# A change to a kernel

A Trainium2 kernel in raw Bass. Each change is traced through the code before it is run; then its result is given, and at the end why.

## The inputs

The reference program's inputs, by name, type and shape:

~~~text
x: float32 [1, 48, 128, 128]
L0_conv_qkv_w: float32 [144, 48]
L0_conv_dw_w: float32 [144, 1, 3, 3]
L0_conv_proj_w: float32 [48, 48]
L0_conv_temperature: float32 [1, 1, 1]
L1_conv_w_in: float32 [288, 48]
L1_conv_w_dw: float32 [288, 1, 3, 3]
L1_conv_fft_mask: float32 [288, 1, 1, 8, 5]
L1_conv_w_out: float32 [48, 144]
L2_conv_A_log: float32 [192, 192]
L2_conv_D_param: float32 [192]
L2_conv_W_B: float32 [192, 192]
L2_conv_b_B: float32 [192]
L2_conv_W_C: float32 [192, 192]
L2_conv_b_C: float32 [192]
L2_conv_W_dt: float32 [192, 192]
L2_conv_b_dt: float32 [192]
L3_conv_w1_off: float32 [48, 48, 3, 3]
L3_conv_b1_off: float32 [48]
L3_conv_w2_off: float32 [4, 48, 1, 1]
L3_conv_b2_off: float32 [4]
L3_conv_w1_mod: float32 [48, 48, 3, 3]
L3_conv_b1_mod: float32 [48]
L3_conv_w2_mod: float32 [48, 48, 1, 1]
L3_conv_b2_mod: float32 [48]
~~~

## The kernel

This version passes the check below. Parts that the changes do not touch are left out, as marked.

~~~python
import numpy as np
from contextlib import ExitStack
import concourse.bass as bass
from concourse import mybir
F32 = mybir.dt.float32
BF16 = mybir.dt.bfloat16
F16 = mybir.dt.float16
I32 = mybir.dt.int32
U32 = mybir.dt.uint32
ALU = mybir.AluOpType
ACT = mybir.ActivationFunctionType
AX = mybir.AxisListType
ds = bass.ds
C = 48
H = W = 128
NPIX = H * W
LO = slice(0, C)
HI = slice(64, 64 + C)
SPAN = 64 + C
GUARD_BELOW = 7
ROWS = 1 + H + GUARD_BELOW
BLK = 512
P = 128
class Names:
# ... lines 25 to 30 left out
    def sem(self, name):
        return self.nc.alloc_semaphore(f"{self.tag}_{name}")
class NormSemaphores:
    def __init__(self, nc):
        n = Names(nc, None, "gn")
        self.stats, self.aggregated, self.group_mean, self.moments, self.group_var = (
            n.sem(s) for s in ("stats", "aggregated", "group_mean", "moments", "group_var"))
# ... lines 38 to 44 stand in the diff
        st = n.sb("stats", [P, nst, 6]) if stats_ready is None else stats_ready
        mv = n.sb("mean_var", [P, 2])
        dev = n.sb("dev", [P, 2])
        w = n.sb("work", [P, 8])
        avg = n.ps("avg", [SPAN, 2])
        stats, aggregated, group_mean, moments, group_var = (
            sems.stats, sems.aggregated, sems.group_mean, sems.moments, sems.group_var)
        step, root, normalised = sems.step, sems.root, sems.normalised
        u = sems.normed
        steps, written = u * 9, sems.written * 4
        sems.normed += 1
        counted = sems.counted
        sems.counted += int(stats_ready is None)
        sems.written += int(write_normalised)
        block = ctx.enter_context(nc.Block())
        quarters = [slice(W + k * NPIX // 4, W + (k + 1) * NPIX // 4) for k in range(4)]
        mean, rstd, shift = w[HI, 0:1], norm[HI, 0:1], norm[HI, 1:2]
        var, sd, t = w[HI, 1:2], w[HI, 2:3], w[HI, 3:4]
        @block.vector
        def _(dve):
            if stats_ready is None:
                with dve.Fori(0, nst) as i:
                    nc.vector.bn_stats(st[HI, ds(i, 1), :].rearrange("p a b -> p (a b)"),
                                       image[HI, ds(i * BLK + W, BLK)]).then_inc(stats, 1)
                dve.wait_ge(stats, (counted + 1) * nst)
# ... lines 70 to 93 left out
            if write_normalised:
                for px in quarters[:2]:
                    nc.vector.tensor_scalar(image[LO, px], image[HI, px], rstd, shift,
                                            ALU.mult, ALU.add).then_inc(normalised, 1)
                dve.wait_ge(normalised, written + 4)
        if beside_sync is not None:
            block.sync(beside_sync)
        if beside_pool is not None:
            block.gpsimd(beside_pool)
        @block.tensor
        def _(pe):
            pe.wait_ge(aggregated, u + 1)
            nc.tensor.matmul(avg[:, 0:1], gmean[HI, :], mv[HI, 0:1], start=True, stop=True).then_inc(group_mean, 1)
            pe.wait_ge(moments, u + 1)
# ... lines 108 to 115 stand in the diff
                    nc.scalar.activation(image[LO, px], image[HI, px], ACT.Identity, bias=shift,
                                         scale=rstd).then_inc(normalised, 1)
def wait_past(eng, sem, value):
    if not isinstance(value, int) or value > 0:
        eng.wait_ge(sem, value)
def conv_taps():
    return [(0, 0)] + [(dy, dx) for dy in (-1, 0, 1) for dx in (-1, 0, 1) if (dy, dx) != (0, 0)]
def conv3x3_split(nc, psum, w_split, x_split, row0, signal):
    taps = conv_taps()
    for k, (dy, dx) in enumerate(taps):
        tap = 3 * (dy + 1) + dx + 1
        rows = x_split[0:SPAN, ds((row0 + dy) * W, 4 * W)].rearrange("c (r w) -> c r w", w=W)
        o0, o1 = max(0, -dx), W - max(0, dx)
        for half in range(2):
            ins = nc.tensor.matmul(psum[:, :, o0:o1], w_split[half][:, tap, :], rows[:, :, o0 + dx:o1 + dx],
# ... lines 131 to 140 left out
KQUARTER = NPIX // 4
# ... lines 142 to 157 left out
QUARTERS = [slice(W + k * NPIX // 4, W + (k + 1) * NPIX // 4) for k in range(4)]
def attention_layer(nc, image, gmean, norm, sems, ident, d, stats):
    with ExitStack() as layer:
# ... lines 161 to 166 left out
        with ExitStack() as front:
# ... lines 168 to 174 left out
            group_norm(nc, "gn0", image, gmean, norm, sems, False, stats_ready=stats)
            project_qkv(nc, image, norm, ident, halves, values, x_split, qk_split, v_split, ones, least)
        attend(nc, image, halves, values, out_w, bound, temp, stats)
def load_and_prepare(nc, image, ident, d, x_split, qk_split, v_split, ones, least, stats, out_w, bound, temp):
    with ExitStack() as ctx:
# ... lines 180 to 186 left out
        scale = n.sb("scale", [P, 2 * C + 8])
        ps_s = n.ps("ps_s", [P, 4 * C])
        loaded, proj_loaded, cleared, padded, prepared = (n.sem(s) for s in (
            "loaded", "proj_loaded", "cleared", "padded", "prepared"))
        image_loaded = [n.sem(f"image_loaded{k}") for k in range(4)]
        multiplied, absolute, summed, v_sum, made, split_made, copied, zeroed, counted = (n.sem(s) for s in (
# ... lines 193 to 197 left out
        block = ctx.enter_context(nc.Block())
        @block.sync
        def _(sp):
            sp.dma_start(w1[:, :], d["qkv_w"]).then_inc(loaded, 16)
            sp.dma_start(dw[:, :, :], d["dw_w"].partition_broadcast(C)).then_inc(loaded, 16)
            sp.dma_start(temp[:, :], d["temperature"].partition_broadcast(P)).then_inc(loaded, 16)
            for k in range(4):
                px = slice(k * NPIX // 4, (k + 1) * NPIX // 4)
                sp.dma_start(image[HI, QUARTERS[k]], d["x"][:, px]).then_inc(image_loaded[k], 16)
            sp.wait_ge(prepared, 1)
            sp.dma_start(out_w[LO, HI], d["proj_w"]).then_inc(proj_loaded, 16)
            sp.dma_start(out_w[HI, HI], d["proj_w"]).then_inc(proj_loaded, 16)
            sp.wait_ge(loaded, 48)
            sp.wait_ge(proj_loaded, 32)
        @block.gpsimd
        def _(pool):
# ... lines 214 to 229 left out
            for g, (split, cols) in enumerate(((qk_split, LO), (qk_split, HI), (v_split, LO))):
                src = w[:, :, g * C:(g + 1) * C]
# ... lines 232 to 242 left out
        def _(pe):
            pe.wait_ge(summed, 8)
            pe.wait_ge(prepared, 8)
            nc.tensor.matmul(ps_s[0:SPAN, 0:3 * C], all_ones[:, :], w_abs[:, :], start=True, stop=True).then_inc(v_sum, 1)
            for part in (LO, HI):
                nc.tensor.matmul(ps_s[part, 3 * C:3 * C + 1], w_abs[:, 2 * C:3 * C], all_ones[:, 0:1],
                                 start=True, stop=True).then_inc(v_sum, 1)
        @block.scalar
        def _(act):
            act.wait_ge(multiplied, 1)
            nc.scalar.activation(w_abs9[:, :, :], w[:, :, :], ACT.Abs).then_inc(absolute, 1)
            act.wait_ge(padded, 2)
            nc.scalar.copy(image[32:64, W:(1 + H) * W].rearrange("p (h w) -> p h w", w=W),
                           image[32:64, 0:W].unsqueeze(1).broadcast_to([32, H, W])).then_inc(zeroed, 1)
            for g, (split, cols) in enumerate(((qk_split, LO), (qk_split, HI), (v_split, LO))):
                act.wait_ge(split_made, 2 * g + 2)
                for half in range(2):
                    nc.scalar.copy(split[half][HI, :, cols], split[half][LO, :, cols]).then_inc(copied, 1)
            act.wait_ge(zeroed, 1)
            act.wait_ge(copied, 6)
# ... lines 263 to 328 left out
def project_qkv(nc, image, norm, ident, halves, values, x_split, qk_split, v_split, ones, least):
    with ExitStack() as ctx:
# ... lines 331 to 343 left out
        cleared, x_high, lowered_dve, lowered_act, x_low = (n.sem(s) for s in (
            "cleared", "x_high", "lowered_dve", "lowered_act", "x_low"))
# ... lines 346 to 350 left out
        block = ctx.enter_context(nc.Block())
# ... lines 352 to 355 left out
        def _(sp):
            with sp.Fori(0, nblk) as i:
                px = ds(i * BLK, BLK)
                sp.wait_ge(hi_ready, i + 1)
                for side, place in ((0, 0), (0, 1), (1, 0), (1, 2)):
                    sp.dma_start(halves[side, place * C:(place + 1) * C, px],
                                 hi[(LO, HI)[side], :]).then_inc(q_stored, 16)
                sp.wait_ge(lo_ready, i + 1)
                for side, place in ((0, 2), (1, 1)):
                    sp.dma_start(halves[side, place * C:(place + 1) * C, px],
                                 lo[(LO, HI)[side], :]).then_inc(q_stored, 16)
            sp.wait_ge(q_stored, 96 * nblk)
        @block.gpsimd
        def _(pool):
            pool.wait_ge(lowered_dve, 1)
            nc.gpsimd.memset(values[:, :, :], 0.0).then_inc(cleared, 1)
            pool.wait_ge(cleared, 1)
            nc.gpsimd.memset(values[:, :, V_ONE:V_ONE + 1], 1.0).then_inc(cleared, 1)
            pool.wait_ge(cleared, 2)
# ... lines 375 to 453 left out
        def _(act):
            def split_high(k):
                nc.scalar.activation(x_split[LO, QUARTERS[k]], image[HI, QUARTERS[k]], ACT.Identity, bias=shift,
                                     scale=rstd).then_inc(x_high, 1)
            def lower(k):
                nc.scalar.activation(image[LO, QUARTERS[k]], image[HI, QUARTERS[k]], ACT.Identity, bias=shift,
                                     scale=rstd).then_inc(lowered_act, 1)
# ... lines 461 to 463 left out
            def rows(i, s, j, first=False):
# ... lines 465 to 488 left out
def attend(nc, image, halves, values, out_w, bound, temp, stats):
    with ExitStack() as ctx:
# ... lines 491 to 503 left out
        projected, inverted, divided, added, counted = (n.sem(s) for s in (
            "projected", "inverted", "divided", "added", "counted"))
        block = ctx.enter_context(nc.Block())
# ... lines 507 to 516 left out
        def _(sp):
            def load_queries(b, slot):
                px = ds(b * BLK, BLK)
                for r in range(4):
                    load_rows(sp, queries[:, slot, :, :], r, q_rows[:, px], q_loaded[slot])
            def load_keys(piece):
                cols = slice(piece * KCOLS, (piece + 1) * KCOLS)
                for r in range(4):
                    px = slice(r * KQUARTER + cols.start, r * KQUARTER + cols.stop)
                    load_rows(sp, keys[:, :, cols], r, k_rows[:, px], k_loaded[piece])
            for piece in range(KPIECES):
                load_keys(piece)
            load_queries(1, 1)
            with sp.Fori(1, NQB // 2) as pair:
                for slot in range(2):
                    sp.wait_ge(scores_ready, (pair * 2 + slot - 1) * UNITS)
                    load_queries(pair * 2 + slot, slot)
        @block.gpsimd
        def _(pool):
            with pool.Fori(0, NQB) as b:
                pool.wait_ge(divided, (b + 1) * PIECES)
                pool.nop(nofuse=True)
                px = ds(b * BLK + W, BLK)
                nc.gpsimd.tensor_tensor(image[HI, px], image[HI, px], rden[HI, :], ALU.add).then_inc(added, 1)
            pool.wait_ge(added, NQB)
# ... lines 542 to 592 left out
        def _(act):
            def copy_sums(b):
                act.wait_ge(used, (b + 1) * UNITS)
                wait_past(act, projected, b)
                nc.scalar.copy(sums_sb[:, :], sums[:, b % 2, :]).then_inc(sums_copied, 1)
            for r in range(4):
                load_rows(act, queries[:, 0, :, :], r, q_rows[:, 0:BLK], q_loaded[0])
            for u in range(ALL_UNITS):
                act.wait_ge(scores_ready, u + 1)
                wait_past(act, used, u + 1 - RING)
                nc.scalar.activation(prob[:, u % RING, :], scores[:, u % SLOTS_S, :], ACT.Exp, bias=bound[:, 0:1],
                                     scale=temp[:, 0:1]).then_inc(prob_ready, 1)
                if u >= UNITS and u % UNITS == RING:
                    copy_sums(u // UNITS - 1)
            copy_sums(NQB - 1)
        @block.vector
        def _(dve):
# ... lines 610 to 614 left out
            def invert(b, piece):
                dve.wait_ge(projected, b + 1)
                wait_past(dve, added, b)
# ... lines 618 to 623 left out
            def count(b):
                dve.wait_ge(added, b + 1)
                nc.vector.bn_stats(stats[HI, b, :], image[HI, b * BLK + W:(b + 1) * BLK + W]).then_inc(counted, 1)
# ... lines 627 to 642 left out
PATCH = 8
HALF = PATCH // 2
HID = 3 * C
REST = HID - P
MIX = 2 * P + 32 + REST
NPR = H // PATCH
SLAB = PATCH + 2
WP = W + 2
TAPS = 9
PLACES = 6
HALOS = 4
GELUS = 3
PE_ROWS = 6
# ... lines 656 to 662 stand in the diff
        fwd = n.sb("fwd", [P, P])
        inv = n.sb("inv", [P, P])
        mask = n.sb("mask", [P, MIX])
        mask2 = n.sb("mask2", [P, MIX])
        dwa = n.sb("dwa", [P, TAPS])
        dwb = n.sb("dwb", [P, TAPS])
        dwc = n.sb("dwc", [SPAN, TAPS])
        diag = n.sb("diag", [P, TAPS, P])
        w_oa = n.sb("w_oa", [P, C])
        w_oc = n.sb("w_oc", [P, SPAN])
        staged_x = n.sb("staged_x", [C, 2 * PATCH, PATCH, PATCH // 2])[:, :, :, :].rearrange("c a b e -> c (a b e)")
        x_t = n.sb("x_t", [P, 4, C])
        spec = n.sb("spec", [SPAN, 4, P])
        ym = n.sb("ym", [P, 4, MIX])
        slab_a = n.sb("slab_a", [P, 2, SLAB, WP])
        slab_b = n.sb("slab_b", [P, 2, SLAB, WP])
        slab_c = n.sb("slab_c", [SPAN, 2, HALF + 2, WP])
        gate_a = n.sb("gate_a", [P, 2 * BLK])
        gate_c = n.sb("gate_c", [P, BLK])
# ... lines 682 to 688 stand in the diff
        conv_a, tap_a, tap_b, tap_c, gelu_a, gelu_c, gated, product, added, counted = (
# ... lines 690 to 728 stand in the diff
        ps_d = n.ps("ps_d", [P, BLK])
        ps_m = n.ps("ps_m", [P, BLK])
# ... lines 731 to 736 stand in the diff
                for t in taps:
                    if t == 0:
                        pe.wait_ge(placed, k * PLACES + 4)
                        pe.wait_ge(halo, k * HALOS + 1)
                        wait_past(pe, gelu_a, GELUS * k - 1)
                    for out, row0, nrow in ((ps_d, 0, HALF), (ps_m, HALF, PE_ROWS - HALF)):
                        src = slab_a[:, ph, t // 3 + row0:t // 3 + row0 + nrow, t % 3:t % 3 + W]
                        last = nc.tensor.matmul(out[:, 0:nrow * W].rearrange("c (r w) -> c r w", w=W), diag[:, t, :], src,
                                                start=t == 0, stop=t == TAPS - 1)
                    if t == TAPS - 1:
                        last.then_inc(conv_a, 1)
            def output(k, halves=2, ncol=BLK):
                pe.wait_ge(gated, 2 * k + 2)
                wait_past(pe, added, 2 * k)
                m = 64 * (halves - 1) + C
                nc.tensor.matmul(ps_o[0:m, 0:ncol], w_oc[:, 0:m], gate_c[:, 0:ncol], start=True, stop=False)
# ... lines 753 to 756 left out
            def transform(r, hf, ph, conv, out):
# ... lines 758 to 791 left out
                rows_of = inv[:, :].rearrange("k (p y x) -> k p y x", y=PATCH, x=PATCH)
# ... lines 793 to 803 left out
            iteration(1, 1, out=False)
            with pe.Fori(1, NPR // 2) as i:
                for ph in range(2):
                    iteration(i * 2 + ph, ph)
            depthwise(NPR - 1, 1, range(TAPS))
# ... lines 809 to 815 stand in the diff
                                        start=t == 0, stop=t == TAPS - 1)
            last.then_inc(conv_a, 1)
            output(NPR, 1, W)
        @block.scalar
        def _(act):
            def stage(r, hf):
                q = r * 2 + hf
                wait_past(act, turned, q)
                src = image[HI, ds(r * (PATCH * W) + W, PATCH * W)].rearrange(
                    "c (y p x) -> c p y x", y=PATCH, x=PATCH)[:, 8 * hf:8 * hf + 8]
                dst = staged_x.rearrange("c (p y x) -> c p y x", y=PATCH, x=PATCH)
                nc.scalar.activation(dst, src, ACT.Identity, bias=norm[HI, 1:2], scale=norm[HI, 0:1]).then_inc(staged, 1)
            def convolved(k):
                wait_past(act, conv_a, k + 1)
                wait_past(act, tap_a, (k + 1) * TAPS)
            def halos(r, ph):
                act.wait_ge(placed, r * PLACES)
                convolved(r - 2)
                nc.scalar.copy(slab_a[:, ph, 0:2, :], slab_a[:, 1 - ph, SLAB - 2:SLAB, :]).then_inc(halo, 1)
                wait_past(act, tap_b, (r - 1) * TAPS)
                nc.scalar.copy(slab_b[:, ph, 0:2, :], slab_b[:, 1 - ph, SLAB - 2:SLAB, :]).then_inc(halo, 1)
                wait_past(act, tap_c, (r - 1) * TAPS)
                nc.scalar.copy(slab_c[upper, ph, 0:2, :], slab_c[lower, 1 - ph, HALF:HALF + 2, :]).then_inc(halo, 1)
            def place(r, hf, ph, b):
# ... lines 840 to 843 left out
                if b < 2:
                    slab = (slab_a, slab_b)[b]
                    dst = slab[:, ph, 2:SLAB, columns].rearrange("c y (p x) -> c y p x", x=PATCH)
                    src = ps_i[:, use % 2, :].rearrange("c (p y x) -> c y p x", y=PATCH, x=PATCH)
                else:
                    dst = slab_c[:, ph, 2:HALF + 2, columns].rearrange("c y (p x) -> c y p x", x=PATCH)
                    src = ps_i[0:SPAN, use % 2, 0:BLK // 2].rearrange("c (p y x) -> c y p x", y=HALF, x=PATCH)
                nc.scalar.copy(dst, src).then_inc(placed, 1)
            def join(r, ph):
                act.wait_ge(placed, r * PLACES + PLACES)
                nc.scalar.copy(slab_c[lower, ph, 0:2, :], slab_c[upper, ph, HALF:HALF + 2, :]).then_inc(halo, 1)
# ... lines 855 to 859 left out
            def gelus_dve(k, ph):
                act.wait_ge(tap_a, k * TAPS + TAPS)
# ... lines 862 to 865 left out
            def gelus_c(k, ph, bases=(0, 64), ncol=BLK):
                act.wait_ge(tap_c, k * TAPS + TAPS)
# ... lines 868 to 872 left out
            def transform(r, hf, ph, conv=True, out=True, follow=True):
# ... lines 874 to 883 left out
                nc.scalar.copy(spec[LO, :, :], ps_x[:, :, :]).then_inc(spectrum_copied, 1)
# ... lines 885 to 891 left out
                if hf == 0:
                    wait_past(act, tap_b, (r - 1) * TAPS)
                place(r, hf, ph, 1)
                if hf == 0:
                    wait_past(act, tap_c, (r - 1) * TAPS)
# ... lines 897 to 921 left out
        def _(dve):
            def tap(sem, acc, slab, w, k, t, ph, row0, nrow):
                if t > 0:
                    dve.wait_ge(sem, k * TAPS + t)
                src = slab[:, ph, row0 + t // 3:row0 + t // 3 + nrow, t % 3:t % 3 + W]
# ... lines 927 to 932 left out
                ins.then_inc(sem, 1)
# ... lines 934 to 950 left out
            def gates(k, ph, ncol=2 * BLK):
                dve.wait_ge(gelu_a, GELUS * k + (GELUS if ncol > BLK else 1))
                dve.wait_ge(tap_b, k * TAPS + TAPS)
# ... lines 954 to 956 left out
                dve.wait_ge(tap_c, k * TAPS + TAPS)
# ... lines 958 to 960 left out
            def add(k, hh, ncol=BLK):
                dve.wait_ge(product, k + 1)
                px = ds(k * (PATCH * W) + hh * BLK, ncol)
                nc.vector.tensor_tensor(image[HI, px], ps_o[64 * hh:64 * hh + C, 0:ncol], image[HI, px],
                                        ALU.add).then_inc(added, 1)
            def count(j):
                dve.wait_ge(added, j + 2)
                nc.vector.bn_stats(stats[HI, ds(j, 1), :].rearrange("c a b -> c (a b)"),
                                   image[HI, ds(j * BLK + W, BLK)]).then_inc(counted, 1)
            def mix(r, hf):
                q = r * 2 + hf
                for t in range(4):
# ... lines 973 to 975 left out
                    nc.vector.tensor_tensor(ym[:, t, :], ps_y[:, t % 2, 0:MIX], mask[:, :], ALU.mult).then_inc(masked, 1)
# ... lines 977 to 1005 left out
            with dve.Fori(2, NPR // 2) as i:
                for ph in range(2):
                    iteration(i * 2 + ph, ph)
            for t in range(TAPS):
                taps(NPR - 1, 1, t)
            for k in (NPR - 2, NPR - 1):
                gates(k, k % 2)
                for hh in range(2):
                    add(k, hh)
                    count(k * 2 + hh - 1)
# ... lines 1016 to 1022 stand in the diff
            gates(NPR, 0, W)
            add(NPR, 0, W)
            count(2 * NPR - 1)
            dve.wait_ge(counted, 2 * NPR)
WIN = 2
D = C * WIN * WIN
D1 = D - P
NT = H // WIN
L = NT * NT
HALF_D = D // 2
GD = 6
NG = D // GD
CH = 1024
NCH = L // CH
SLOTS = GD + GD // 2
STEPS = SLOTS * NCH
TB = 32
UNIT = GD * TB
UNITS_Y = CH // P
# ... lines 1042 to 1060 stand in the diff
        w_dt = n.sb("w_dt", [SPAN, WIN, D])
        w_u = n.sb("w_u", [SPAN, WIN, D])
        bias_bc = n.sb("bias_bc", [P, 4])
        bias_dt = n.sb("bias_dt", [HALF_D, 2])
        bias_neg = n.sb("bias_neg", [HALF_D, 2])
        bias_two = n.sb("bias_two", [HALF_D, 2])
        skip_w = n.sb("skip_w", [HALF_D, 2])
        skip = n.sb("skip", [HALF_D, BLK])
        first = n.sb("first", [HALF_D, 2, BLK])
        second = n.sb("second", [HALF_D, 2, BLK])
        once = n.sb("once", [HALF_D, 2, BLK])
        pos = n.sb("pos", [HALF_D, 2, BLK])
# ... lines 1073 to 1099 stand in the diff
            for k, t in enumerate((b_c[3][HALF_K:P, :], b_c[4][0:HALF_K, :])):
                pool.wait_ge(cleared, 3 + k)
                nc.gpsimd.memset(t, 0.0).then_inc(cleared, 1)
            pool.wait_ge(loaded, 16 * nload)
            nc.gpsimd.tensor_scalar(bias_neg[:, :], bias_dt[:, :], -1.0, None, ALU.mult).then_inc(cleared, 1)
            nc.gpsimd.tensor_scalar(bias_two[:, :], bias_dt[:, :], 2.0, None, ALU.mult).then_inc(cleared, 1)
            pool.wait_ge(cleared, 7)
        group_norm(nc, "gn2", image, gmean, norm, sems, False, beside_sync=load_weights, beside_pool=clear,
                   stats_ready=stats)
# ... lines 1109 to 1111 left out
        block = ctx.enter_context(nc.Block())
        def rows_of(part, k, a):
            return image[part, W + k * NPIX // 4:W + (k + 1) * NPIX // 4].rearrange(
                "c (y a x) -> c a y x", a=WIN, x=W)[:, a]
        @block.sync
        def _(sp):
            def tokens(i):
                for half in range(2):
                    rows = slice(half * HALF_D, (half + 1) * HALF_D)
                    sp.wait_ge(skipped, i * 2 + half + 1)
                    sp.nop(nofuse=True)
                    sp.dma_start(skip_rows[rows, ds(i * BLK, BLK)], skip[:, :]).then_inc(skip_stored, 16)
                    for k in range(3):
                        if k < 2:
                            sp.wait_ge(split, i * 6 + half * 3 + (1, 3)[k])
                        else:
                            sp.wait_ge(low_split, i * 4 + half * 2 + 2)
                        sp.nop(nofuse=True)
                        sp.dma_start(parts[rows, :, k, ds(i * BLK, BLK)], part[:, half, k, :, :]).then_inc(
                            part_stored[half], 16)
            with sp.Fori(0, nblk) as i:
                tokens(i)
            sp.wait_ge(skip_stored, 32 * nblk)
            for half in range(2):
                sp.wait_ge(part_stored[half], 48 * nblk)
        @block.gpsimd
        def _(pool):
            def low_parts(i):
                for half in range(2):
                    nlow = i * 4 + half * 2
                    pool.wait_ge(split, i * 6 + half * 3 + 3)
                    wait_past(pool, part_stored[half], 48 * i)
                    nc.gpsimd.tensor_tensor(rest[:, half, :, :], rest[:, half, :, :], part[:, half, 1, :, :],
                                            ALU.subtract).then_inc(low_split, 1)
                    pool.wait_ge(low_split, nlow + 1)
                    nc.gpsimd.tensor_copy(part[:, half, 2, :, :], rest[:, half, :, :]).then_inc(low_split, 1)
            for i in range(nblk):
                low_parts(i)
        @block.tensor
        def _(pe):
            def project(out, w, i):
                for b in range(WIN):
                    rows = image[0:SPAN, ds(i * (16 * W) + W, 16 * W)].rearrange(
# ... lines 1155 to 1158 left out
            def deltas(i, first=False):
                for half in range(2):
# ... lines 1161 to 1164 left out
                    project(ps_dt[:, half, :], lambda b: w_dt[:, b, f], i).then_inc(dt_ready, 1)
            def inputs(i, first=False):
                for half in range(2):
# ... lines 1168 to 1171 left out
                    project(ps_u[:, half, :], lambda b: w_u[:, b, f], i).then_inc(u_ready, 1)
            def stats(i, first=False):
                for k in range(4):
                    if not first:
                        pe.wait_ge(bc_copied, (i - 1) * 5 + (1, 2, 3, 5)[k])
                    pe.nop(nofuse=True)
                    project(ps_b[:, k, :], lambda b: w_bc[:, b, k, :], i).then_inc(bc_ready, 1)
            pe.wait_ge(paired_dve, 1)
            pe.wait_ge(paired_act, 1)
            deltas(0, True)
            stats(0, True)
            pe.wait_ge(paired_dve, 5)
            pe.wait_ge(paired_act, 3)
# ... lines 1185 to 1193 left out
        def _(act):
            def first_absolute(i):
                act.wait_ge(dt_ready, i * 2 + 2)
# ... lines 1197 to 1206 left out
            def exponentials(i, levels):
                for level, t in levels:
                    act.wait_ge(absolute, i * 4 + level * 2 + 2)
                    nc.scalar.activation(t[:, :, :], t[:, :, :], ACT.Exp, scale=-1.0).then_inc(exponential, 1)
# ... lines 1211 to 1214 left out
            def copy_stats(i, ks):
                for k in ks:
                    act.wait_ge(bc_ready, i * 4 + k + 1)
                    act.nop(nofuse=True)
                    if k < 3:
                        nc.scalar.activation(b_c[k][:, ds(i * BLK, BLK)], ps_b[:, k, :], ACT.Identity,
                                             bias=bias_bc[:, k:k + 1]).then_inc(bc_copied, 1)
# ... lines 1222 to 1236 left out
            for k in (0, 2, 3):
                nc.scalar.activation(rows_of(HI, k, 1), rows_of(HI, k, 1), ACT.Identity, bias=norm[HI, 1:2],
                                     scale=norm[HI, 0:1]).then_inc(paired_act, 1)
# ... lines 1240 to 1305 left out
def scan(nc, image, d, b_c, parts, y_rows, kept_image, returned):
    with ExitStack() as ctx:
# ... lines 1308 to 1312 left out
        rows = n.sb("rows", [P, 2, CH], BF16)
# ... lines 1314 to 1325 left out
        loaded, decayed, negated = n.sem("loaded"), n.sem("decayed"), n.sem("negated")
# ... lines 1327 to 1334 left out
            def _(sp):
                for dst, src in ((decay[:, :], d["a_log"]), (spread_f, d["spread"]), (diagonal[:, :], d["diagonal"]),
                                 (pick[:, :], d["pick"])):
                    sp.dma_start(dst, src).then_inc(loaded, 16)
                sp.wait_ge(loaded, 64)
            @block.scalar
            def _(act):
                act.wait_ge(loaded, 64)
                nc.scalar.activation(decay[:, :], decay[:, :], ACT.Exp).then_inc(decayed, 1)
            @block.vector
            def _(dve):
                dve.wait_ge(loaded, 64)
                nc.vector.memset(spread[:, :, :, :], 0.0).then_inc(negated, 1)
                nc.vector.memset(rows[:, :, :], 0.0).then_inc(negated, 1)
                nc.vector.memset(picked[:, :], 0.0).then_inc(negated, 1)
                dve.wait_ge(negated, 3)
                nc.vector.tensor_copy(spread[0:ROWS_G, :, :, :].rearrange("p a s m -> p (a s m)"),
                                      spread_f).then_inc(negated, 1)
                dve.wait_ge(decayed, 1)
                nc.vector.tensor_scalar(decay[:, :], decay[:, :], -1.0, None, ALU.mult).then_inc(negated, 1)
                dve.wait_ge(negated, 5)
        block = ctx.enter_context(nc.Block())
# ... lines 1357 to 1532 left out
        def _(pool):
            def group(g):
                for k in range(STEPS):
                    s, c, slot = g * STEPS + k, k // SLOTS, k % SLOTS
                    pool.wait_ge(du_copied, s + 1)
                    wait_past(pool, state_ready, s - 2)
                    b = b_c[0 if slot < GD else 1]
                    nc.gpsimd.tensor_tensor(drive[k % 3], du_sb[k % 3], b[:, c * CH:(c + 1) * CH],
                                            ALU.mult).then_inc(drive_ready, 1)
            for g in range(NG):
                group(g)
# ... lines 1544 to 1549 left out
CHUNK_Y = 32
NCHUNK = H // CHUNK_Y
PIECE_Y = 16
# ... lines 1553 to 1563 left out
NTILE, PER = L // P, 4
NSUM = NTILE // PER
def box_layer(nc, image, gmean, norm, sems, ident, d, out, y_rows, skip_rows, kept_image, returned):
    cells = nc.dram_tensor("cells", [NPIX, PAIR_ROW], F32, kind="Internal").ap()
    with ExitStack() as ctx:
# ... lines 1569 to 1578 left out
        stats = n.sb("stats", [P, NPIX // BLK, 6])
# ... lines 1580 to 1599 left out
        (cleared, loaded, absolute, made, summed, weights_made, rows_scaled, weights_split) = (n.sem(name) for name in (
            "cleared", "loaded", "absolute", "made", "summed", "weights_made", "rows_scaled", "weights_split"))
        y_loaded = [n.sem("y_loaded0"), n.sem("y_loaded1")]
        y_summed, y_turned, y_added, counted = (n.sem(name) for name in ("y_summed", "y_turned", "y_added", "counted"))
# ... lines 1604 to 1610 left out
        weighed, reduced, divided, turned, added, stored = (n.sem(name) for name in (
            "weighed", "reduced", "divided", "turned", "added", "stored"))
# ... lines 1613 to 1620 left out
            def _(act):
                for k in range(2, 4):
                    px = slice(k * NPIX // 4, (k + 1) * NPIX // 4)
                    act.dma_start(image[HI, W + px.start:W + px.stop], kept_image[:, px]).then_inc(returned[k], 16)
                act.wait_ge(loaded, 160)
                nc.scalar.activation(w_abs9, w1, ACT.Abs).then_inc(absolute, 1)
                act.wait_ge(absolute, 1)
# ... lines 1628 to 1685 left out
            def _(pe):
                for k in range(NTILE):
                    g = k // PER
                    if k % PER == 0:
                        pe.wait_ge(y_summed, g + 1)
                    if k >= 4:
                        pe.wait_ge(y_added, 2 * (k - 3))
                    for place in range(4):
                        src = y_in[:, g % 2, k % PER, :].rearrange("p (c q) -> p q c", q=4)[:, place]
                        last = nc.tensor.transpose(turned_y[:, k % 4, place, :], src, ident[:, :])
                    last.then_inc(y_turned, 1)
                    if k == 24:
                        pe.wait_ge(made, 9)
                        nc.tensor.matmul(ps_s[0:C, 0:SPAN], all_ones[:, :], w_abs[:, :], start=True,
                                         stop=True).then_inc(summed, 1)
                        nc.tensor.matmul(ps_s[:, SPAN:SPAN + 1], w_abs[:, :], all_ones[:, 0:1], start=True,
                                         stop=True).then_inc(summed, 1)
# ... lines 1703 to 1745 left out
        block = ctx.enter_context(nc.Block())
        quarters = [slice(W + k * NPIX // 4, W + (k + 1) * NPIX // 4) for k in range(4)]
        turns = CHUNK_Y // TURN_Y
        parts = C * CHUNK_Y // BLK
# ... lines 1750 to 1753 left out
        def _(sp):
            table = cells.rearrange("(x y) f -> x y f", y=H)
            for k in range(NCHUNK):
                sp.wait_ge(copied, (k + 1) * 2 * parts)
                sp.dma_start(table[:, k * CHUNK_Y:(k + 1) * CHUNK_Y, :],
                             whole[:, k % 2, :, :, :].rearrange("p y e c -> p y (e c)")).then_inc(table_stored[k % 2], 16)
            for i in range(NGROUP):
                sp.wait_ge(added, i + 1)
                sp.dma_start(out[:, i * BLK:(i + 1) * BLK], image[HI, i * BLK + W:(i + 1) * BLK + W]).then_inc(stored, 16)
            sp.wait_ge(stored, 16 * NGROUP)
        @block.gpsimd
        def _(pool):
            for k in range(2):
                pool.wait_ge(table_stored[k], 16 * NCHUNK // 2)
            for y in range(H):
                if y % PIECE_Y == 0:
                    pool.wait_ge(boxed, y // PIECE_Y + 1)
                wait_past(pool, weighed, y + 1 - GOT)
                for k in range(CORNERS):
                    nc.gpsimd.indirect_dma_start(
                        got[:, y % GOT, k * CELL:(k + 1) * CELL], None, cells,
                        bass.IndirectOffsetOnAxis(index[:, k, y:y + 1], 0)).then_inc(gathered[y % GOT], 16)
# ... lines 1776 to 1900 left out
        def _(dve):
# ... lines 1902 to 1904 left out
            def split_low(k):
# ... lines 1906 to 1910 left out
                px = quarters[k]
# ... lines 1912 to 1946 left out
            def add(i):
                dve.wait_ge(turned, i + 1)
                px = slice(i * BLK + W, (i + 1) * BLK + W)
# ... lines 1950 to 1980 left out
class Boxes:
# ... lines 1982 to 1999 left out
    def piece(self, p, heads, b2, boxed):
# ... lines 2001 to 2003 left out
        rows = slice(p * PIECE_Y, (p + 1) * PIECE_Y)
# ... lines 2005 to 2038 left out
        for ey in range(2):
            for dy in range(2):
                dst = self.weight[:, rows, 8 * ey:8 * ey + 8].rearrange("p y (e b s) -> p y e b s", b=2, s=2)
# ... lines 2042 to 2050 left out
def real_fourier(m=PATCH):
    half = m // 2
    pairs = [(ky, kx) for kx in range(1, half) for ky in range(m)]
# ... lines 2054 to 2056 left out
    rows, freqs = [], []
# ... lines 2058 to 2065 left out
def constants():
    basis, _ = real_fourier()
    two = np.zeros((P, P))
# ... lines 2069 to 2071 left out
    group[64:, 64:] = np.kron(np.eye(C // 3), np.full((3, 3), 1 / 3))
    spread = np.zeros((GD, 2, 3, 2, SLOTS, P), np.float32)
    for f in range(GD):
        low, columns = (f, slice(0, HALF_K)) if f < GD // 2 else (f - GD // 2, slice(HALF_K, P))
        for kind in range(2):
            spread[f, kind, :, kind, f, :] = 1
            spread[f, kind, :, kind, GD + low, columns] = 1
    spread = spread.reshape(ROWS_G, 2 * SLOTS * P)
    place_in_block = np.arange(P)
    diagonal = (place_in_block[:, None] % TB == np.arange(TB)[None, :]).astype(np.float32)
    block_of = (place_in_block[:, None] // TB == np.arange(4)[None, :]).astype(np.float32)
    pick = np.zeros((C, 4, C, 4), np.float32)
    for c in range(C):
        for place in range(4):
            pick[c, place, c, place] = 1
    pick = pick.reshape(C, 4, D)
# ... lines 2088 to 2094 stand in the diff
        "w_pick": pick,
        "triangle": np.ascontiguousarray(np.stack([np.triu(np.ones((P, P), np.float32), -k) for k in range(2)], 1)),
        "centre": np.ascontiguousarray(np.stack(np.broadcast_arrays(pixel[:, None], pixel[None, :]), -1)),
        "fourier_fwd": np.ascontiguousarray(two.T).astype(np.float32),
    }
def mix_order(a, axis):
    a = np.moveaxis(a, axis, -1)
    out = np.zeros(a.shape[:-1] + (MIX,), a.dtype)
    out[..., 0:P] = a[..., 0:P]
    out[..., P:2 * P] = a[..., HID:HID + P]
    out[..., 2 * P:2 * P + REST] = a[..., P:HID]
    out[..., 2 * P + 32:MIX] = a[..., HID + P:]
    return out
def host_layout(i):
    f = np.ascontiguousarray
    _, freqs = real_fourier()
# ... lines 2111 to 2118 left out
    last = a[:, P:D].reshape(NG, 2, GD // 2, D1).transpose(0, 2, 1, 3).reshape(NG, GD // 2, P)
# ... lines 2120 to 2123 left out
    return {
# ... lines 2125 to 2146 left out
        "mask": mix_order(np.stack([fm[:, ky, kx] for ky, kx in freqs]), 1),
        "mask_mirror": mix_order(np.stack([fm[:, ky, kx] for ky, kx in mirror]), 1),
    }
def program(nc, d, out):
    with ExitStack() as ctx:
        n = Names(nc, ctx, "k")
        image = n.sb("image", [P, ROWS * W])
        norm = n.sb("norm", [P, 2])
        gmean = n.sb("gmean", [SPAN, SPAN])
        ident = n.sb("ident", [P, P])
        loaded = n.sem("loaded")
        with nc.Block() as block:
            @block.sync
            def _(sp):
                sp.dma_start(gmean[:, :], d["gmean"]).then_inc(loaded, 16)
                sp.dma_start(ident[:, :], d["ident"]).then_inc(loaded, 16)
# ... lines 2163 to 2172 stand in the diff
    from concourse.bass_utils import run_bass_kernel_spmd
    nc = bacc.Bacc("TRN2", target_bir_lowering=False, num_devices=1)
    arrays = {**host_layout({k: np.asarray(v) for k, v in inputs.items()}), **constants()}
    d = {k: nc.dram_tensor(f"in_{k}", a.shape, mybir.dt.from_np(a.dtype), kind="ExternalInput").ap()
         for k, a in arrays.items()}
    out = nc.dram_tensor("out_image", (C, NPIX), F32, kind="ExternalOutput").ap()
# ... lines 2179 to 2181 left out
~~~

## The check

Each version is built for the chip and then run in the instruction-level simulator with its race detector on. The run must end, and the outputs must be finite and agree with the reference within bounds. A version can fail by a data race, a semaphore race, a deadlock, NaN or inf, wrong values, a read of memory that it has not written, or a refusal by the build. The simulator fills memory that was never written with NaN and refuses most reads of bytes that still belong to an earlier tile. The race detector takes semaphore waits and drains, with what follows from them, as order. Queue order serves between TensorE's matmuls and transposes, except in the row-tile case below; on another engine it does not order a compute instruction's write after an earlier compute instruction's read, whatever the distance. It also counts as data races, when nothing orders them, two engines on one PSUM bank and 32-partition quadrant, reads included; two matmuls from different row tiles of one tiling mode into one bank and quadrant; and two Pool instructions in which different Q7 cores both read or both write the same 16 partitions, the cores being counted from each operand's start partition. A wait on an engine's compute instruction covers its earlier compute instructions. Most reads of SBUF or PSUM bytes last written under another tensor's name are refused, padding included.

## Change 1, to the kernel above

~~~diff
--- before.py
+++ after.py
@@ -38,7 +38,7 @@
         self.step, self.root, self.normalised = n.sem("step"), n.sem("root"), n.sem("normalised")
         self.normed = self.counted = self.written = 0
 def group_norm(nc, tag, image, gmean, norm, sems, write_normalised, beside_sync=None, beside_pool=None,
-               stats_ready=None):
+               stats_ready=None, first_scalar=None, last_scalar=None):
     with ExitStack() as ctx:
         n = Names(nc, ctx, tag)
         nst = NPIX // BLK
@@ -108,8 +108,12 @@
             nc.tensor.matmul(avg[:, 1:2], gmean[HI, :], dev[HI, 1:2], start=True, stop=True).then_inc(group_var, 1)
         @block.scalar
         def _(act):
+            if first_scalar is not None:
+                first_scalar(act)
             act.wait_ge(step, steps + 3)
             nc.scalar.activation(sd, var, ACT.Sqrt).then_inc(root, 1)
+            if last_scalar is not None:
+                last_scalar(act)
             if write_normalised:
                 act.wait_ge(step, steps + 9)
                 for px in quarters[2:]:
@@ -656,7 +660,7 @@
 MID = (PE_ROWS - HALF) * W
 TURN_AT = MIX
 TAPS_BESIDE = ((range(0, 2), range(2, 4)), (range(0), range(4, TAPS)))
-def patch_filter_layer(nc, image, gmean, norm, sems, ident, d, stats):
+def patch_filter_layer(nc, image, gmean, norm, sems, ident, d, stats, kept_image, kept):
     with ExitStack() as ctx:
         n = Names(nc, ctx, "p")
         w_in = n.sb("w_in", [SPAN, MIX])
@@ -682,7 +686,8 @@
         acc_a = n.sb("acc_a", [P, 2, PATCH - PE_ROWS, W])
         acc_b = n.sb("acc_b", [P, 2, PATCH, W])
         acc_c = n.sb("acc_c", [SPAN, 2, HALF, W])
-        loaded, cleared, made = n.sem("loaded"), n.sem("cleared"), n.sem("made")
+        loaded, masks_loaded, dwa_loaded, cleared, made = (n.sem(s) for s in (
+            "loaded", "masks_loaded", "dwa_loaded", "cleared", "made"))
         staged, turned, turned_copied, spectrum, spectrum_copied, mixed, masked, inverted, placed, halo = (
             n.sem(s) for s in ("staged", "turned", "turned_copied", "spectrum", "spectrum_copied", "mixed", "masked",
                                "inverted", "placed", "halo"))
@@ -690,39 +695,43 @@
             n.sem(s) for s in ("conv_a", "tap_a", "tap_b", "tap_c", "gelu_a", "gelu_c", "gated", "product", "added",
                                "counted"))
         upper, lower = slice(0, C), slice(64, 64 + C)
-        def load_weights(sp):
-            pairs = ((fwd[:, :], d["fourier_fwd"]), (inv[:, :], d["fourier_inv"]),
-                     (mask[0:64, :], d["mask"]), (mask[64:P, :], d["mask"]),
-                     (mask2[0:64, :], d["mask_mirror"]), (mask2[64:P, :], d["mask_mirror"]),
-                     (dwa[:, :], d["w_dw"][0:P, :]), (dwb[:, :], d["w_dw"][HID:HID + P, :]),
-                     (w_oa[:, :], d["w_out"][0:P, :]))
-            for dst, src in pairs:
-                sp.dma_start(dst, src).then_inc(loaded, 16)
+        def load_masks(sp):
+            for dst, src in ((mask[0:64, :], d["mask"]), (mask[64:P, :], d["mask"]), (mask2[0:64, :], d["mask_mirror"]),
+                             (mask2[64:P, :], d["mask_mirror"])):
+                sp.dma_start(dst, src).then_inc(masks_loaded, 16)
+            sp.dma_start(fwd[:, :], d["fourier_fwd"]).then_inc(loaded, 16)
             sp.wait_ge(cleared, 3)
             sp.dma_start(w_in[LO, :], d["w_in"]).then_inc(loaded, 16)
+            sp.dma_start(inv[:, :], d["fourier_inv"]).then_inc(loaded, 16)
+            sp.dma_start(w_oa[:, :], d["w_out"][0:P, :]).then_inc(loaded, 16)
+            sp.wait_ge(masks_loaded, 64)
+            sp.wait_ge(loaded, 16 * 11)
+        def load_taps(act):
+            act.dma_start(dwa[:, :], d["w_dw"][0:P, :]).then_inc(dwa_loaded, 16)
+            act.dma_start(dwb[:, :], d["w_dw"][HID:HID + P, :]).then_inc(loaded, 16)
+            act.wait_ge(cleared, 3)
             for base in (0, 64):
-                sp.dma_start(dwc[base:base + REST, :], d["w_dw"][P:HID, :]).then_inc(loaded, 16)
-                sp.dma_start(dwc[base + 32:base + C, :], d["w_dw"][HID + P:2 * HID, :]).then_inc(loaded, 16)
-                sp.dma_start(w_oc[base + 32:base + C, base:base + C], d["w_out"][P:HID, :]).then_inc(loaded, 16)
-            sp.wait_ge(loaded, 16 * 16)
+                act.dma_start(dwc[base:base + REST, :], d["w_dw"][P:HID, :]).then_inc(loaded, 16)
+                act.dma_start(dwc[base + 32:base + C, :], d["w_dw"][HID + P:2 * HID, :]).then_inc(loaded, 16)
+                act.dma_start(w_oc[base + 32:base + C, base:base + C], d["w_out"][P:HID, :]).then_inc(loaded, 16)
+        def make_diagonals(act):
+            act.wait_ge(dwa_loaded, 16)
+            for t in range(TAPS):
+                nc.scalar.activation(diag[:, t, :], ident[:, :], ACT.Copy, scale=dwa[:, t:t + 1]).then_inc(made, 1)
+            act.wait_ge(made, 1 + TAPS)
         def prepare(pool):
             nc.gpsimd.memset(w_oc[:, :], 0.0).then_inc(cleared, 1)
             nc.gpsimd.memset(dwc[:, :], 0.0).then_inc(cleared, 1)
             nc.gpsimd.memset(w_in[:, :], 0.0).then_inc(cleared, 1)
-            for t in (slab_a, slab_b, slab_c):
+            for t in (slab_a, slab_b):
                 nc.gpsimd.memset(t[:, :, :, :], 0.0).then_inc(cleared, 1)
-            nc.gpsimd.memset(gate_c[:, :], 0.0).then_inc(cleared, 1)
-            nc.gpsimd.memset(spec[:, :, :], 0.0).then_inc(cleared, 1)
-            pool.wait_ge(loaded, 16 * 16)
+            pool.wait_ge(masks_loaded, 64)
             nc.gpsimd.tensor_tensor(mask[:, :], mask[:, :], mask2[:, :], ALU.add).then_inc(made, 1)
-            pool.wait_ge(made, 1)
-            nc.gpsimd.tensor_scalar(mask[:, :], mask[:, :], 0.5, None, ALU.mult).then_inc(made, 1)
-            for t in range(TAPS):
-                nc.gpsimd.tensor_scalar(diag[:, t, :], ident[:, :], dwa[:, t:t + 1], None, ALU.mult).then_inc(made, 1)
-            pool.wait_ge(made, 2 + TAPS)
+            for t in (slab_c[:, :, :, :], gate_c[:, :], spec[:, :, :]):
+                nc.gpsimd.memset(t, 0.0).then_inc(cleared, 1)
             pool.wait_ge(cleared, 8)
-        group_norm(nc, "gn1", image, gmean, norm, sems, False, beside_sync=load_weights, beside_pool=prepare,
-                   stats_ready=stats)
+        group_norm(nc, "gn1", image, gmean, norm, sems, False, beside_sync=load_masks, beside_pool=prepare,
+                   stats_ready=stats, first_scalar=load_taps, last_scalar=make_diagonals)
         ps_x = n.ps("ps_x", [C, 4, P])
         ps_y = n.ps("ps_y", [P, 2, BLK])
         ps_i = n.ps("ps_i", [P, 2, BLK])
@@ -731,6 +740,11 @@
         ps_o = n.ps("ps_o", [SPAN, BLK])
         ps_t = ps_y[:, 1, TURN_AT:TURN_AT + 4 * C].rearrange("p (t c) -> p t c", c=C)
         block = ctx.enter_context(nc.Block())
+        @block.sync
+        def _(sp):
+            for j in range(2 * NPR):
+                sp.wait_ge(added, j + 2)
+                sp.dma_start(kept_image[:, j * BLK:(j + 1) * BLK], image[HI, W + j * BLK:W + (j + 1) * BLK]).then_inc(kept, 16)
         @block.tensor
         def _(pe):
             def depthwise(k, ph, taps):
@@ -809,7 +823,7 @@
             for k in (NPR - 2, NPR - 1):
                 output(k)
             pe.wait_ge(halo, NPR * HALOS + 1)
-            pe.wait_ge(made, 4 + TAPS)
+            pe.wait_ge(made, 3 + TAPS)
             pe.wait_ge(gelu_a, GELUS * NPR - 1)
             for t in range(TAPS):
                 last = nc.tensor.matmul(ps_d[:, 0:W], diag[:, t, :], slab_a[:, 0, t // 3, t % 3:t % 3 + W],
@@ -1016,7 +1030,7 @@
             dve.wait_ge(halo, NPR * HALOS + 3)
             for slab in (slab_a, slab_b, slab_c):
                 nc.vector.memset(slab[:, 0, 2, :], 0.0).then_inc(made, 1)
-            dve.wait_ge(made, 5 + TAPS)
+            dve.wait_ge(made, 4 + TAPS)
             for t in range(TAPS):
                 tap(tap_b, acc_b, slab_b, dwb, NPR, t, 0, 0, 1)
                 tap(tap_c, acc_c, slab_c, dwc, NPR, t, 0, 0, 1)
@@ -1042,19 +1056,18 @@
 ROWS_G = GD * 2 * 3
 HALF_K = P // 2
 SIGMOID_1 = float(1.0 / (1.0 + np.exp(-1.0)))
-def scan_layer(nc, image, gmean, norm, sems, ident, d, stats):
+def scan_layer(nc, image, gmean, norm, sems, ident, d, stats, kept_image, kept):
     parts = nc.dram_tensor("parts", [D, 2, 3, L], BF16, kind="Internal").ap()
     y_rows = nc.dram_tensor("y_rows", [D, L], F32, kind="Internal").ap()
     skip_rows = nc.dram_tensor("skip_rows", [D, L], F32, kind="Internal").ap()
-    kept_image = nc.dram_tensor("kept_image", [C, NPIX], F32, kind="Internal").ap()
     with ExitStack() as layer:
         ln = Names(nc, layer, "s")
         b_c = [ln.sb(name, [P, L]) for name in ("b0", "b1", "c0", "c_even", "c_odd")]
-        project_tokens(nc, image, gmean, norm, sems, d, b_c, parts, skip_rows, kept_image, stats)
+        project_tokens(nc, image, gmean, norm, sems, d, b_c, parts, skip_rows, kept, stats)
         returned = [ln.sem(f"returned{k}") for k in range(4)]
         scan(nc, image, d, b_c, parts, y_rows, kept_image, returned)
     return y_rows, skip_rows, kept_image, returned
-def project_tokens(nc, image, gmean, norm, sems, d, b_c, parts, skip_rows, kept_image, stats):
+def project_tokens(nc, image, gmean, norm, sems, d, b_c, parts, skip_rows, kept, stats):
     with ExitStack() as ctx:
         n = Names(nc, ctx, "t")
         w_bc = n.sb("w_bc", [SPAN, WIN, 4, P])
@@ -1073,27 +1086,24 @@
         both = n.sb("both", [HALF_D, 2, BLK])
         rest = n.sb("rest", [HALF_D, 2, 2, BLK])
         part = n.sb("part", [HALF_D, 2, 3, 2, BLK], BF16)
-        names = ("loaded", "cleared", "kept", "paired_dve", "paired_act", "dt_ready", "u_ready", "bc_ready", "bc_copied",
+        names = ("loaded", "cleared", "paired_dve", "paired_act", "dt_ready", "u_ready", "bc_ready", "bc_copied",
                  "absolute", "exponential", "logarithm", "softened", "positive", "softplus", "delta_u", "skipped",
                  "split", "low_split", "skip_stored", "part_stored0", "part_stored1")
-        (loaded, cleared, kept, paired_dve, paired_act, dt_ready, u_ready, bc_ready, bc_copied,
+        (loaded, cleared, paired_dve, paired_act, dt_ready, u_ready, bc_ready, bc_copied,
          absolute, exponential, logarithm, softened, positive, softplus, delta_u, skipped,
          split, low_split, skip_stored, part_stored0, part_stored1) = (n.sem(s) for s in names)
         part_stored = [part_stored0, part_stored1]
         nblk = L // BLK
         nload = 9
         def load_weights(sp):
-            for k in range(4):
-                px = slice(k * NPIX // 4, (k + 1) * NPIX // 4)
-                sp.dma_start(kept_image[:, px], image[HI, W + px.start:W + px.stop]).then_inc(kept, 16)
             for dst, src in ((bias_bc[:, :], d["b_bc"]), (bias_dt[:, :], d["b_dt"]), (skip_w[:, :], d["skip"])):
                 sp.dma_start(dst, src).then_inc(loaded, 16)
             sp.wait_ge(cleared, 3)
             for dst, src in ((w_bc, d["w_bc"]), (w_dt, d["w_dt"]), (w_u, d["w_pick"])):
                 for rows, places in ((LO, slice(0, WIN)), (HI, slice(WIN, 2 * WIN))):
                     sp.dma_start(dst[rows], src[:, places]).then_inc(loaded, 16)
+            sp.wait_ge(kept, 16 * 2 * NPR)
             sp.wait_ge(loaded, 16 * nload)
-            sp.wait_ge(kept, 64)
         def clear(pool):
             for t in (w_bc[:, :, :, :], w_dt[:, :, :], w_u[:, :, :]):
                 nc.gpsimd.memset(t, 0.0).then_inc(cleared, 1)
@@ -2088,7 +2098,7 @@
     return {
         "gmean": group,
         "ident": np.eye(P, dtype=np.float32),
-        "fourier_inv": two.astype(np.float32),
+        "fourier_inv": (two / 2).astype(np.float32),
         "spread": spread,
         "diagonal": diagonal,
         "pick": block_of,
@@ -2163,10 +2173,12 @@
                 sp.wait_ge(loaded, 32)
         sems = NormSemaphores(nc)
         stats = n.sb("stats", [P, NPIX // BLK, 6])
+        kept_image = nc.dram_tensor("kept_image", [C, NPIX], F32, kind="Internal").ap()
+        kept = n.sem("kept")
         with nc.cleanup_on_exit():
             attention_layer(nc, image, gmean, norm, sems, ident, d, stats)
-        patch_filter_layer(nc, image, gmean, norm, sems, ident, d, stats)
-        rows = scan_layer(nc, image, gmean, norm, sems, ident, d, stats)
+        patch_filter_layer(nc, image, gmean, norm, sems, ident, d, stats, kept_image, kept)
+        rows = scan_layer(nc, image, gmean, norm, sems, ident, d, stats, kept_image, kept)
         box_layer(nc, image, gmean, norm, sems, ident, d, out, *rows)
 def kernel(**inputs):
     import concourse.bacc as bacc
~~~

### Trace

1. The diff, in order.
 - `group_norm`: hooks `first_scalar` and `last_scalar` on ACT, around the Sqrt.
 - `patch_filter_layer`: new parameters `kept_image`, `kept`.
 - New semaphores `masks_loaded`, `dwa_loaded`.
 - `load_weights` becomes `load_masks` (SP queue) and `load_taps` (ACT queue); `make_diagonals` moves the nine `diag` writes from Pool to ACT.
 - `prepare`: the 0.5 scaling of `mask` and the diagonals go; three memsets move after the mask add.
 - Main block: new SP loop storing image blocks to `kept_image`.
 - Thresholds on `made`: 4 to 3 and 5 to 4 (plus TAPS).
 - `scan_layer`, `project_tokens`: four stores removed, wait on `kept` now `16 * 2 * NPR`.
 - `fourier_inv`: halved.
 - `program`: allocates `kept_image` and `kept`.

2. ACT hooks: can they close a cycle? ACT runs two DMAs, `act.wait_ge(cleared, 3)`, six DMAs, `act.wait_ge(step, steps + 3)`, Sqrt, `act.wait_ge(dwa_loaded, 16)`, nine activations, `act.wait_ge(made, 1 + TAPS)`. Pool's first three memsets wait on nothing, so cleared reaches 3. `step` comes from DVE and does not need ACT before the Sqrt. The tenth `made` is Pool's mask add, which needs `masks_loaded` 64, from SP's first four DMAs, issued before any SP wait. No edge returns to ACT.

3. Count on `loaded`. SP: fwd, w_in, inv, w_oa, 4. ACT: dwb plus 2 × 3, 7. Sum 11, and `sp.wait_ge(loaded, 16 * 11)` asks for 176. Several DMAs share the semaphore, from two queues; the Trainium skill's DMA page warns that only the full count means all data has landed. The only wait printed on it is for the full sum, so no subset can meet it. `masks_loaded`: four DMAs, waits for 64. `dwa` has a semaphore of its own and is the one load used inside the block.

4. Memset against DMA. `w_oc`, `dwc` and `w_in` are memsets 1 to 3 on one Pool queue. ACT's writes to `dwc` and `w_oc` and SP's write to `w_in` follow waits for 3, and a wait on the third covers the first two. Masks, fwd, inv, w_oa, dwa and dwb get no memset and are fully written by their DMAs: mask rows 0:64 and 64:P, the others whole. Closed.

5. Pool's list: w_oc, dwc, w_in, slab_a, slab_b (cleared 5), wait for masks, mask add (made +1), slab_c, gate_c, spec (cleared 8), `pool.wait_ge(cleared, 8)`. Is the mask add finished before the next block reads `mask`? It lies before the last memset on the same engine, so Pool's wait covers it, and ACT's wait for `made` 10 does too. Every Pool operand starts at partition 0, so the Q7 cores own the same partitions in each. Nothing in Pool's remaining list reads bytes another Pool instruction writes.

6. The diagonals. `nc.scalar.activation(diag[:, t, :], ident[:, :], ACT.Copy, scale=dwa[:, t:t + 1])`: input [128,128], output [128,128], SBUF both, fp32, scale [128,1] per partition. The Trainium skill's ScalarE page allows a scale pointer operand on an ACTIVATE; it says Copy's id gets its own operand handling in the back end without stating a prohibition on scale. No bias is passed. A builder check for Copy with a pointer scale is a small open point. The operands: `ident` was loaded in `program` with a wait for 32; `dwa` after `dwa_loaded` 16. Outputs are disjoint in t. Value: ident times the tap, as Pool's multiply gave. Completion: ACT waits for all ten `made` counts, and the depthwise matmuls reading `diag` come in a later block.

7. Does the moved 0.5 appear exactly once? Before: ym = ps_y × 0.5(mask + mirror), then `inv`. Now: ym = ps_y × (mask + mirror), then inv = `two / 2`. The inverse is linear and comes before the GELU, and halving is exact in fp32. `fourier_fwd` stays `two.T`, undivided. The printed use of `inv` is `rows_of = inv[:, :]...` in the PE transform. The product occurs on the path staged image, fwd, mix, mask, inv. Equal values.

8. `made` in the tail. Old base was 2 + TAPS = 11; now 1 + 9 = 10. DVE adds three memsets: slab_a 11, slab_b 12, slab_c 13. PE waits for `3 + TAPS` = 12, formerly 13 with slab_b the thirteenth: the same event. DVE waits for `4 + TAPS` = 13, all three. PE reads slab_a only, covered at 12. The base of 10 was awaited in full in the earlier block, so later increments are DVE's alone.

9. The new SP loop: is block j final when `added` reaches j + 2? `add` writes `ds(k * (PATCH * W) + hh * BLK, ncol)` without the W offset; with a = 2k + hh, columns 512a to 512a + 511. The store of j reads columns 128 + 512j to 639 + 512j.
 - j = 0: 128 to 639, adds a = 0 and 1, count 2.
 - j = 15: 7808 to 8319, adds 15 (7680 to 8191) and 16 (8192 to 8703), count 17.
 - j = 31: 16000 to 16511, adds 31 and the tail `add(NPR, 0, W)` on 16384 to 16511, count 33.
 `count(j)` uses the same window, and its last call `count(2 * NPR - 1)` waits for 33, so 33 arrives. The DVE semaphore covers earlier adds.

10. Can a write come after the store starts reading? The next add after count j + 2 is a = j + 2, starting at 512j + 1024, beyond 639 + 512j. ACT's `stage` and DVE's `bn_stats` only read the image. The printed memsets hit slabs. So the stores race with nothing inside the block.

11. The stores may outlive the block, because SP does not wait on `kept` there. What can touch image or `kept_image` next? gn2 runs with write_normalised False and stats given, so its printed code does not write the image. SP in that block waits `sp.wait_ge(kept, 16 * 2 * NPR)` = 512 = 32 × 16, the full sum. The in-place `paired` activations come in the following block, after gn2's block has closed. The reads of `kept_image` in `scan` and `box_layer` come later still. Image is allocated in `program`, so its bytes are not handed on while the stores run.

12. Names. `kept_image` is now declared once, in `program`, and its old declaration is removed. The call `project_tokens(..., parts, skip_rows, kept, stats)` matches the new signature; the `names` list and the unpacking each lose `kept`, 21 on both sides. `kept` is allocated before `nc.cleanup_on_exit()` is entered, as are `sems` and `stats`, and is first incremented after it. Semaphores grow by two overall; the total cannot be formed, as scan and attention lists are partly left out. No SBUF or PSUM tile is added.

13. Does another SP body exist in the patch block? The lines after `block = ctx.enter_context(nc.Block())` go straight to tensor, then scalar and vector; no printed sync body collides. Lines 897 to 921 are left out.

14. Weighing. The riskiest new access is the store of image block j while adds proceed; `sp.wait_ge(added, j + 2)` closes its start, and `sp.wait_ge(kept, 16 * 2 * NPR)` closes its end before the in-place pairing. Counts on `loaded`, `made`, `cleared` and `kept` agree, and the halving is applied once. What remains is a build refusal of Copy with a pointer scale, or of the semaphore total, neither shown by any printed line. The forecast is a pass.

Verdict before the run: it passes the check (chance of passing: 85 in 100).

### Result

The version passed the check. It also gave the right result on a Trainium2 chip.

## Why change 1 passed

A near version failed with a data race:

~~~text
RaceCondition: Single-core race (core 0)
WRITE(k_image) without proper synchronization with prior op READ(k_image) that updates t_kept to 16, but this WRITE only waited on t_kept >= 0 since its last clear or decrement (32 increments before that are not counted). The prior op is SDMA packets on HWDGE queue of SP (qSPDynamicHW) engines 0,1,2,3,4,5,6,7,8,9,10,11,12,13,14,15 (#532 on engine 0).
Prior Instruction I-56102 :  SP DMACopy out=[dt.float32@kept_image_set:[[16384, 48], [1, 4096]]] in=[dt.float32@k_image_set+1114240:[[17408, 48], [1, 4096]]] queue=qSPDynamicHW mode=Copy oob_is_err=True cce_op=AluOpType.bypass single_packet=False ant_dge_precooked=True  update:S[t_kept]+=16
[cut]
~~~

From that version to this one (the hunks that bear on the fault; 4 others are left out):

~~~diff
--- before.py
+++ after.py
@@ -741,4 +741,9 @@
         ps_t = ps_y[:, 1, TURN_AT:TURN_AT + 4 * C].rearrange("p (t c) -> p t c", c=C)
         block = ctx.enter_context(nc.Block())
+        @block.sync
+        def _(sp):
+            for j in range(2 * NPR):
+                sp.wait_ge(added, j + 2)
+                sp.dma_start(kept_image[:, j * BLK:(j + 1) * BLK], image[HI, W + j * BLK:W + (j + 1) * BLK]).then_inc(kept, 16)
         @block.tensor
         def _(pe):
@@ -1099,7 +1103,5 @@
                 for rows, places in ((LO, slice(0, WIN)), (HI, slice(WIN, 2 * WIN))):
                     sp.dma_start(dst[rows], src[:, places]).then_inc(loaded, 16)
-            for k in range(4):
-                px = slice(k * NPIX // 4, (k + 1) * NPIX // 4)
-                sp.dma_start(kept_image[:, px], image[HI, W + px.start:W + px.stop]).then_inc(kept, 16)
+            sp.wait_ge(kept, 16 * 2 * NPR)
             sp.wait_ge(loaded, 16 * nload)
         def clear(pool):
@@ -1140,5 +1142,4 @@
             with sp.Fori(0, nblk) as i:
                 tokens(i)
-            sp.wait_ge(kept, 64)
             sp.wait_ge(skip_stored, 32 * nblk)
             for half in range(2):
~~~

The SP queue's 32 stores of `image` into `kept_image` are issued in the patch block, whose printed SP body does not wait for their completion. The scan layer later overwrites `image` in place, for example with the `paired_act` activations on `rows_of(HI, k, 1)`. The easiest break is a store still reading `image` at that point.

`sp.wait_ge(kept, 16 * 2 * NPR)` closes it: 32 stores × 16 = 512, awaited inside gn2's SP body, before that block ends and the pairing block starts. Each store also starts late enough: `sp.wait_ge(added, j + 2)` covers columns 512j + 128 to 512j + 639, and the next add begins at 512j + 1024.

The near version issued four stores in `load_weights` but kept `sp.wait_ge(kept, 64)` only after `tokens`, in the next block. Its message shows a WRITE to `k_image` that had waited on `t_kept >= 0` only, against the store at offset 1114240 = 64 × 17408 + 128, the k = 0 quarter. The writing instruction is cut; likely it is a pairing write. In the kernel before the change, `sp.wait_ge(kept, 64)` stood in `load_weights` and protected the same pairing.

The rule, that a wait for a DMA's full semaphore count orders its reads before a later write, comes from the message and the Trainium skill's DMA page.

The trace in hindsight. Step 11 decided it: it placed the wait for 512 in gn2's block, ahead of the in-place pairing, and steps 9 and 10 closed the start of each store with correct columns and counts.

Step 3 is false where it says `dwa` "is the one load used inside the block". The four mask loads are used there too, by Pool's mask add after `pool.wait_ge(masks_loaded, 64)`, so five loads are; the step's conclusion stands.

The pass, in the simulator and on the chip, settles step 6's doubt about `ACT.Copy` with a pointer scale, and step 14's about the semaphore total. Step 11's statement that gn2 does not write the image, and step 13's on the SP body, rested partly on left-out lines.

To carry over. When DMA stores out of a buffer are moved to an earlier block, check that a wait for their full completion count still stands before the first in-place write of that buffer, not merely somewhere later in the kernel.
